# A change to a kernel

A Trainium2 kernel in Tile for eight cores. Each change is traced through the code before it is run; then its result is given, and at the end why.

## The inputs

From the reference program:

~~~python
kernel_name = 'mk_seq_postln_d1_jaxref_r4_b829c3'
~~~

The reference program's inputs, by name, type and shape, before any split over the cores:

~~~text
L0_attn_x: bfloat16 [8, 512, 256]
L0_attn_norm1_w: bfloat16 [256]
L0_attn_norm1_b: bfloat16 [256]
L0_attn_gate_w: bfloat16 [256, 512]
L0_attn_gate_b: bfloat16 [512]
L0_attn_state_w: bfloat16 [256, 256]
L0_attn_state_b: bfloat16 [256]
L0_attn_out_w: bfloat16 [256, 256]
L0_attn_out_b: bfloat16 [256]
L0_attn_norm2_w: bfloat16 [256]
L0_attn_norm2_b: bfloat16 [256]
L0_attn_mlp_w1: bfloat16 [256, 1024]
L0_attn_mlp_b1: bfloat16 [1024]
L0_attn_mlp_w2: bfloat16 [1024, 256]
L0_attn_mlp_b2: bfloat16 [256]
L0_ffn_ln_gamma: bfloat16 [256]
L0_ffn_ln_beta: bfloat16 [256]
L0_ffn_abel_w: bfloat16 [256, 256]
L0_ffn_abel_b: bfloat16 [256]
L0_ffn_moe_gate_w: bfloat16 [256, 8]
L0_ffn_moe_gate_b: bfloat16 [8]
L0_ffn_ew1: bfloat16 [8, 256, 512]
L0_ffn_eb1: bfloat16 [8, 512]
L0_ffn_ew2: bfloat16 [8, 512, 256]
L0_ffn_eb2: bfloat16 [8, 256]
L0_ffn_gens: bfloat16 [3, 256, 256]
L0_ffn_gc_w: bfloat16 [512, 1]
L0_ffn_gc_b: bfloat16 [1]
~~~

## The kernel

This version passes the check below.

~~~python
import math
from contextlib import ExitStack
import concourse.bass as bass
from concourse import mybir
from concourse.kernels.custom_comms.mesh import tile_mesh_allgather_device
from concourse.masks import make_identity
F32 = mybir.dt.float32
F32R = mybir.dt.float32r
BF = mybir.dt.bfloat16
I32 = mybir.dt.int32
ACT = mybir.ActivationFunctionType
OP = mybir.AluOpType
AX = mybir.AxisListType
EPS = 1e-5
NWARM = 15
NWARM2 = 10
CHUNKS = ((0,), (1, 2), (3,))
GROUPS = [list(range(8))]
def input_shard_spec():
    return {"L0_attn_x": (("core_a", "core_b", "hbm"), None, None)}
def run(*streams):
    live = [[g, n] for g, n in streams]
    while live:
        for s in list(live):
            for _ in range(s[1]):
                try:
                    next(s[0])
                except StopIteration:
                    live.remove(s)
                    break
def kernel(tc, ins, outs):
    nc = tc.nc
    I = {k.replace("L0_", ""): v for k, v in ins.items()}
    out = outs[0]
    V, S, G, T = nc.vector, nc.scalar, nc.gpsimd, nc.tensor
    with ExitStack() as st:
        const = st.enter_context(tc.sbuf_pool(name="const", bufs=1))
        work = st.enter_context(tc.sbuf_pool(name="work", bufs=2))
        psA = st.enter_context(tc.psum_pool(name="psA", bufs=2))
        psB = st.enter_context(tc.psum_pool(name="psB", bufs=2))
        psU = st.enter_context(tc.psum_pool(name="psU", bufs=2))
        psX = st.enter_context(tc.psum_pool(name="psX", bufs=1))
        psC = st.enter_context(tc.psum_pool(name="psC", bufs=1))
        def ct(name, shape, dt=F32):
            return const.tile(shape, dt, name=name, tag=name)
        def wt(name, shape, dt=F32, bufs=None, tag=None):
            return work.tile(shape, dt, name=name, tag=tag or name, bufs=bufs)
        def bank(pool, dt=F32, shape=(128, 2, 256)):
            tag = {id(psA): "A", id(psB): "B", id(psU): "U", id(psX): "X", id(psC): "C"}[id(pool)]
            return pool.tile(list(shape), dt, name="bank" + tag, tag=tag)
        xb = ct("xb", [128, 4, 256], BF)
        xsrc = I["attn_x"][0].rearrange("(t p) d -> p t d", p=128)
        nc.sync.dma_start(out=xb[:, 0:2, :], in_=xsrc[:, 0:2, :])
        nc.sync.dma_start(out=xb[:, 2:4, :], in_=xsrc[:, 2:4, :])
        sw_b = ct("sw_b", [128, 2, 256], BF)
        S.dma_start(out=sw_b[:], in_=I["attn_state_w"].rearrange("(k p) n -> p k n", p=128))
        cols = {}
        def vec_rows(name, keys, eng):
            t = ct(name, [64, 128], BF)
            r = 0
            for key, n in keys:
                src = I[key]
                src = src.rearrange("e (m p) -> (e m) p", p=128) if len(src.shape) == 2 else src.rearrange("(m p) -> m p", p=128)
                eng.dma_start(out=t[r:r + n, :], in_=src)
                cols[key] = (name, r)
                r += n
            return t, r
        vE, nE = vec_rows("vrowE", (("attn_norm1_w", 2), ("attn_norm1_b", 2), ("attn_gate_b", 4), ("attn_state_b", 2)), nc.sync)
        def wr(key, k, n):
            t = ct("w_" + key, [128, k, n], F32R)
            G.dma_start(out=t[:], in_=I[key].rearrange("(k p) n -> p k n", p=128))
            return t
        def wb(src, name, k, n, eng=nc.sync):
            t = ct("w_" + name, [128, k, n], BF)
            eng.dma_start(out=t[:], in_=src.rearrange("(k p) n -> p k n", p=128))
            return t
        gw_b = wb(I["attn_gate_w"], "gate_b16", 2, 512, S)
        idb = ct("idb", [128, 128], BF)
        make_identity(nc, idb[:])
        idf = ct("idf", [128, 128], F32)
        make_identity(nc, idf[:])
        state_w = ct("w_attn_state_w", [128, 2, 256], F32R)
        gate_w = ct("w_attn_gate_w", [128, 2, 512], F32R)
        out_w = ct("w_attn_out_w", [128, 2, 256], F32R)
        G.tensor_copy(gate_w[:, 0, :], gw_b[:, 0, :])
        G.tensor_copy(gate_w[:, 1, :], gw_b[:, 1, :])
        G.tensor_copy(state_w[:], sw_b[:])
        pid = nc.sync.partition_id()
        gi = nc.sync.snap(pid % 3)
        gh = nc.sync.snap((pid // 3) % 2)
        gen = ct("gen", [128, 2, 256], BF)
        for k in range(2):
            r0 = gh * 128 if k == 0 else 128 - gh * 128
            for q in range(2):
                c0 = gh * 128 if q == 0 else 128 - gh * 128
                nc.sync.dma_start(out=gen[:, k, q * 128:(q + 1) * 128],
                                  in_=I["ffn_gens"][bass.ds(gi, 1), bass.ds(r0, 128), bass.ds(c0, 128)].rearrange("o p n -> p (o n)"))
        ow_b = wb(I["attn_out_w"], "out_b16", 2, 256)
        G.tensor_copy(out_w[:], ow_b[:])
        brow = ct("brow", [128, 264], BF)
        V.memset(brow[:], 0.0)
        def row(dst, key):
            nc.sync.dma_start(out=dst, in_=I[key].rearrange("(o n) -> o n", o=1))
        row(brow[0:1, 0:256], "attn_out_b")
        row(brow[1:2, 0:256], "attn_mlp_b2")
        mlp_w1 = wb(I["attn_mlp_w1"], "mlp1", 2, 1024)
        vL, nL = vec_rows("vrowL", (("attn_norm2_w", 2), ("attn_norm2_b", 2), ("attn_mlp_b1", 8), ("ffn_ln_gamma", 2),
                                    ("ffn_ln_beta", 2), ("ffn_eb1", 32)), nc.sync)
        mlp_w2 = wb(I["attn_mlp_w2"], "mlp2", 8, 256)
        ew1 = ct("ew1", [128, 8, 2, 512], BF)
        ew2 = ct("ew2", [128, 8, 4, 256], BF)
        def ld_e1(e):
            nc.sync.dma_start(out=ew1[:, e:e + 2].rearrange("p e k n -> p (e k) n"), in_=I["ffn_ew1"][e:e + 2].rearrange("e (k p) n -> p (e k) n", p=128))
        def ld_e2(e):
            nc.sync.dma_start(out=ew2[:, e:e + 2].rearrange("p e k n -> p (e k) n"), in_=I["ffn_ew2"][e:e + 2].rearrange("e (k p) n -> p (e k) n", p=128))
        mg_b = wb(I["ffn_moe_gate_w"], "mg_b16", 2, 8)
        moe_gw = ct("moe_gw", [128, 2, 8], F32R)
        G.tensor_copy(moe_gw[:], mg_b[:])
        abel_w = wb(I["ffn_abel_w"], "abel", 2, 256)
        row(brow[32:33, 256:264], "ffn_moe_gate_b")
        row(brow[32:33, 0:256], "ffn_abel_b")
        ld_e1(0)
        eb2 = ct("eb2", [128, 256], BF)
        V.memset(eb2[:], 0.0)
        nc.sync.dma_start(out=eb2[0:8, :], in_=I["ffn_eb2"][:, :])
        gcw = ct("gcw", [128, 512], BF)
        nc.sync.dma_start(out=gcw[:], in_=I["ffn_gc_w"].rearrange("a b -> (a b)").rearrange("(o n) -> o n", o=1).to_broadcast([128, 512]))
        gcb = ct("gcb", [128, 1], BF)
        nc.sync.dma_start(out=gcb[:], in_=I["ffn_gc_b"].rearrange("(o n) -> o n", o=1).to_broadcast([128, 1]))
        ld_e2(0)
        for e in (2, 4, 6):
            ld_e1(e)
            ld_e2(e)
        sel = {}
        for nm, r0, r1 in (("out", 0, 1), ("out_mlp", 0, 2), ("ffn", 32, 33)):
            sel[nm] = ct("sel_" + nm, [128, 128], BF)
            V.memset(sel[nm][:], 0.0)
            V.memset(sel[nm][r0:r1, :], 1.0)
        id2 = ct("id2", [128, 128], BF)
        V.tensor_scalar(id2[:], idb[:], 2.0, None, op0=OP.mult)
        warm = ct("warm", [128, 1], F32)
        V.memset(warm[:], 0.0)
        epst = ct("epst", [128, 1], F32)
        V.memset(epst[:], EPS)
        def table(name, after):
            ld = S.preload_act_table_set(name)
            for a in after:
                tc.add_manual_dep(ld.ins, a.ins.name, mybir.DependencyInfo(mybir.DependencyClass.NoSync, mybir.DependencyReason.DATA), reason="table order")
            return ld
        def behind(inst, ld):
            tc.add_manual_dep(inst.ins, ld.ins.name, mybir.DependencyInfo(mybir.DependencyClass.NoSync, mybir.DependencyReason.DATA), reason="table order")
        ld0 = table("natural_log_exp_and_others", [])
        mhalf = ct("mhalf", [128, 4], F32)
        G.memset(mhalf[:], -0.5)
        om = ct("om", [128, 128], F32)
        V.memset(om[:], 1.0)
        wz = ct("wz", [128, 256], BF)
        V.memset(wz[:], 0.0)
        iota = ct("iota", [128, 8], F32)
        G.iota(iota[:], pattern=[[1, 8]], base=0, channel_multiplier=0, allow_small_or_imprecise_dtypes=True)
        vecs = {}
        def make_vec(name, rows, n):
            p = bank(psA, BF, (128, 64))
            T.transpose(p[:, :n], rows[:n, :], idb[:n, :n])
            v = ct("v" + name, [128, n], F32)
            V.tensor_copy(v[:], p[:, :n])
            vecs[name] = v
        def col(key, m, n=1):
            name, r = cols[key]
            return vecs[name][:, r + m:r + m + n]
        tab = [ld0]
        ldg = []
        def stats(mv, j, src, tag):
            bs = wt("bs" + tag, [128, 6], bufs=4)
            V.bn_stats(bs[:], src)
            V.bn_aggr(mv[:, j, :], bs[:])
        def rstd_of(mv, n, tag, act=False):
            rs = wt("rs" + tag, [128, n])
            if act:
                behind(S.activation(rs[:], mv[:, :, 1], ACT.Ln, bias=epst[:]), tab[-1])
                last = S.activation(rs[:], rs[:], ACT.Exp, scale=-0.5)
                if tag == "2":
                    ldg.append(table("gelu_and_others", [last]))
            else:
                V.tensor_scalar(rs[:], mv[:, :, 1], EPS, None, op0=OP.add)
                G.tensor_tensor(rs[:], rs[:], mhalf[:, 0:n], op=OP.pow)
            return rs
        def negmul(mv, rs, j, tag):
            t = wt("nm" + tag, [128, 1], bufs=4)
            V.scalar_tensor_tensor(t[:], mv[:, j, 0:1], -1.0, rs, op0=OP.mult, op1=OP.mult)
            return t
        ybuf = ct("ybuf", [128, 2, 512], F32R)
        def front():
            wp = bank(psC, shape=(128, 256))
            for _ in range(NWARM):
                T.matmul(wp[:], lhsT=wz[:, 0:128], rhs=wz[:], start=True, stop=True)
            xtp = bank(psA, BF, (128, 2, 512))
            for t in range(4):
                for f in range(2):
                    xtr = T.transpose(xtp[:, f, t * 128:(t + 1) * 128], xb[:, t, f * 128:(f + 1) * 128], idb[:])
            wp = bank(psB, shape=(128, 256))
            for i in range(NWARM2):
                w = T.matmul(wp[:], lhsT=wz[:, 0:128], rhs=wz[:], start=True, stop=True)
                if i == 0:
                    behind(w, xtr)
            mv = wt("mv1", [128, 4, 2])
            for t in range(4):
                stats(mv, t, xb[:, t, :], "1")
            rs = rstd_of(mv, 4, "1", act=True)
            xT = wt("xT", [128, 2, 512], BF, bufs=1)
            for f in range(2):
                S.copy(xT[:, f, :], xtp[:, f, :])
            make_vec("vrowE", vE, nE)
            wneg = wt("wneg", [128, 2])
            jw = wt("jw", [128, 256], BF, bufs=1)
            for k in range(2):
                S.activation(jw[:], sw_b[:, k, :], ACT.Copy, scale=-1.0 / 256, accum_out=wneg[:, k:k + 1])
            vv = wt("vv", [128, 2, 2])
            V.tensor_tensor(vv[:, :, 0], col("attn_norm1_w", 0, 2), wneg[:], op=OP.mult)
            vhl = wt("vhl", [128, 2, 2], BF)
            V.tensor_copy(vhl[:, :, 0], vv[:, :, 0])
            V.tensor_tensor(vhl[:, :, 1], vv[:, :, 0], vhl[:, :, 0], op=OP.subtract)
            bw = wt("bw", [128, 2])
            V.tensor_tensor(bw[:], col("attn_norm1_b", 0, 2), wneg[:], op=OP.mult)
            V.scalar_tensor_tensor(vv[:, :, 1], col("attn_state_b", 0, 2), 1.0 / 256, bw[:], op0=OP.mult, op1=OP.subtract)
            scp = bank(psU, shape=(128, 2))
            for k in range(2):
                T.matmul(scp[:], lhsT=om[:], rhs=vv[:, k, :], start=k == 0, stop=k == 1)
            sc = wt("sc", [128, 2])
            V.tensor_copy(sc[:], scp[:])
            zrp = bank(psU, shape=(128, 4, 2))
            for t in range(4):
                for k in range(2):
                    T.matmul(zrp[:, t, :], lhsT=xT[:, k, t * 128:(t + 1) * 128], rhs=vhl[:, k, :], start=k == 0, stop=k == 1)
            zr = wt("zr", [128, 4])
            V.tensor_reduce(zr[:], zrp[:], axis=AX.X, op=OP.add)
            V.scalar_tensor_tensor(zr[:], mv[:, :, 0], sc[:, 0:1], zr[:], op0=OP.mult, op1=OP.subtract)
            V.tensor_tensor(zr[:], zr[:], rs[:], op=OP.mult)
            zc = wt("zc", [128, 4])
            V.tensor_scalar(zc[:], zr[:], sc[:, 1:2], 40.0, op0=OP.add, op1=OP.min)
            behind(S.activation(zc[:], zc[:], ACT.Exp), ld0)
            S.activation(zc[:], zc[:], ACT.Ln, bias=1.0)
            dd = wt("dd", [128, 2, 4])
            V.scalar_tensor_tensor(dd[:, 0, :], zr[:], sc[:, 1:2], zc[:], op0=OP.add, op1=OP.max)
            last = S.activation(dd[:, 1, :], dd[:, 0, :], ACT.Exp, scale=-1.0)
            lds = table("silu_and_others", [last])
            xn = wt("xn", [128, 4, 256], bufs=1)
            for t in range(4):
                if t != 1:
                    V.tensor_scalar(xn[:, t, :], xb[:, t, :], mv[:, t, 0:1], rs[:, t:t + 1], op0=OP.subtract, op1=OP.mult)
                else:
                    nm = negmul(mv, rs[:, t:t + 1], t, "1")
                    S.activation(xn[:, t, :], xb[:, t, :], ACT.Identity, bias=nm[:], scale=rs[:, t:t + 1])
            tps = [bank(psA, shape=(128, 512)) for _ in range(2)]
            xnT = wt("xnT", [128, 2, 512], F32R, bufs=1)
            for h in range(2):
                sl = slice(h * 256, h * 256 + 256)
                for f in range(2):
                    for t in (2 * h, 2 * h + 1):
                        T.transpose(tps[f][:, t * 128:(t + 1) * 128], xn[:, t, f * 128:(f + 1) * 128], idf[:])
                S.activation(xnT[:, 0, sl], tps[0][:, sl], ACT.Identity, bias=col("attn_norm1_b", 0), scale=col("attn_norm1_w", 0))
                V.tensor_scalar(xnT[:, 1, sl], tps[1][:, sl], col("attn_norm1_w", 1), col("attn_norm1_b", 1), op0=OP.mult, op1=OP.add)
            dlb, dAb = bank(psX, shape=(128, 512)), bank(psC, shape=(128, 512))
            for q, p in enumerate((dlb, dAb)):
                for t in range(4):
                    T.matmul(p[:, t * 128:(t + 1) * 128], lhsT=dd[:, q, t:t + 1].to_broadcast([128, 128]), rhs=idf[:], start=True, stop=True)
            yield
            dls = wt("dls", [128, 512], bufs=1)
            S.copy(dls[:], dlb[:])
            silus = []
            gt = wt("gt", [128, 2, 512], bufs=1)
            gg = wt("gg", [128, 2, 512], F32R, bufs=1)
            for m in range(4):
                gp = bank(psU, shape=(128, 512))
                for k in range(2):
                    T.matmul(gp[:], lhsT=gate_w[:, k, m * 128:(m + 1) * 128], rhs=xnT[:, k, :], start=k == 0, stop=k == 1)
                silus.append(S.activation((gt if m < 2 else gg)[:, m % 2, :], gp[:], ACT.Silu, bias=col("attn_gate_b", m)))
                behind(silus[-1], lds)
            xg = wt("xg", [128, 2, 512], F32R, bufs=1)
            for m in range(2):
                V.tensor_tensor(xg[:, m, :], xnT[:, m, :].bitcast(F32), gt[:, m, :], op=OP.mult)
            yield
            ups, bps = [], []
            for dst, src in ((ups, xg), (bps, gg)):
                for m in range(2):
                    p = bank(psU if len(ups) < 2 else psB, shape=(128, 512))
                    for k in range(2):
                        T.matmul(p[:], lhsT=state_w[:, k, m * 128:(m + 1) * 128], rhs=src[:, k, :], start=k == 0, stop=k == 1)
                    dst.append(p)
            tab.append(table("natural_log_exp_and_others", silus))
            yield
            v = wt("v", [128, 2, 512], bufs=1, tag="xn")
            ud = wt("ud", [128, 2, 512], bufs=1, tag="gt")
            fr.update(v=v, ud=ud, ups=ups, bps=bps, dls=dls, dAb=dAb)
            yield
        fr = {}
        def scan(c):
            v, ud, ups, bps, dls, dAb = (fr[k] for k in ("v", "ud", "ups", "bps", "dls", "dAb"))
            tl = CHUNKS[c]
            a, b = tl[0] * 128, tl[-1] * 128 + 128
            sl = slice(a, b)
            for m in range(2):
                V.scalar_tensor_tensor(ud[:, m, sl], ups[m][:, sl], col("attn_state_b", m), dls[:, sl], op0=OP.add, op1=OP.mult)
            for m in range(2):
                V.scalar_tensor_tensor(v[:, m, sl], bps[m][:, sl], col("attn_state_b", m), ud[:, m, sl], op0=OP.add, op1=OP.mult)
                init = 0.0 if c == 0 else ybuf[:, m, a - 1:a].bitcast(F32)
                V.tensor_tensor_scan(ybuf[:, m, sl], dAb[:, sl], v[:, m, sl], init, op0=OP.mult, op1=OP.add)
            if c == 0:
                make_vec("vrowL", vL, nL)
            yield
        st_ = [dict() for _ in CHUNKS]
        def x1_into(p, t, last):
            T.matmul(p, lhsT=(idb if last else id2)[:], rhs=xb[:, t, :], start=True, stop=False)
            T.matmul(p, lhsT=sel["out" if last else "out_mlp"][:], rhs=brow[:, 0:256], start=False, stop=False)
            for k in range(2):
                T.matmul(p, lhsT=ybuf[:, k, t * 128:(t + 1) * 128], rhs=out_w[:, k, :], start=False, stop=last and k == 1)
        def normalize(dst, src, mv, rs, j, tag):
            if j % 2 == 0:
                V.tensor_scalar(dst, src, mv[:, j, 0:1], rs, op0=OP.subtract, op1=OP.mult)
            else:
                nm = negmul(mv, rs, j, tag)
                S.activation(dst, src, ACT.Identity, bias=nm[:], scale=rs)
        def pre(c):
            d, tl = st_[c], CHUNKS[c]
            n = len(tl)
            N = n * 128
            pp = (psA, psB)[c % 2]
            x1 = bank(pp, shape=(128, n, 256))
            mv = wt("mv2", [128, n, 2])
            for j in range(n):
                x1_into(x1[:, j, :], tl[j], True)
                stats(mv, j, x1[:, j, :], "2")
            rs = rstd_of(mv, n, "2", act=c == 0)
            yield
            x2 = wt("x2", [128, n, 256], BF, bufs=1)
            for j in range(n):
                normalize(x2[:, j, :], x1[:, j, :], mv, rs[:, j:j + 1], j, "2")
            tp = bank(pp, BF, (128, 2, N))
            for f in range(2):
                for j in range(n):
                    T.transpose(tp[:, f, j * 128:(j + 1) * 128], x2[:, j, f * 128:(f + 1) * 128], idb[:])
            yield
            x2T = wt("x2T", [128, 2, N], BF)
            S.activation(x2T[:, 0, :], tp[:, 0, :], ACT.Identity, bias=col("attn_norm2_b", 0), scale=col("attn_norm2_w", 0))
            V.tensor_scalar(x2T[:, 1, :], tp[:, 1, :], col("attn_norm2_w", 1), col("attn_norm2_b", 1), op0=OP.mult, op1=OP.add)
            yield
            hT = wt("hT", [128, 8, N], BF, bufs=1)
            q = 4 // n
            for h in range(8 // q):
                hp = bank(pp, shape=(128, q, N))
                for mm in range(q):
                    m = q * h + mm
                    for k in range(2):
                        T.matmul(hp[:, mm, :], lhsT=mlp_w1[:, k, m * 128:(m + 1) * 128], rhs=x2T[:, k, :], start=k == 0, stop=k == 1)
                for mm in range(q):
                    m = q * h + mm
                    behind(S.activation(hT[:, m, :], hp[:, mm, :], ACT.Gelu, bias=col("attn_mlp_b1", m)), ldg[0])
                yield
            s = bank(pp, shape=(128, n, 256))
            mv = wt("mv3%d" % c, [128, n, 2], bufs=1)
            for j in range(n):
                x1_into(s[:, j, :], tl[j], False)
                for k in range(8):
                    T.matmul(s[:, j, :], lhsT=hT[:, k, j * 128:(j + 1) * 128], rhs=mlp_w2[:, k, :], start=False, stop=k == 7)
                stats(mv, j, s[:, j, :], "3")
                yield
            rs = wt("rs3%d" % c, [128, 2, n], bufs=1)
            V.tensor_scalar(rs[:, 0, :], mv[:, :, 1], 1.0 + EPS, EPS * EPS, op0=OP.mult, op1=OP.add)
            V.tensor_scalar(rs[:, 1, :], mv[:, :, 1], EPS, None, op0=OP.add)
            for i in range(2):
                G.tensor_tensor(rs[:, i, :], rs[:, i, :], mhalf[:, 0:n], op=OP.pow)
            xf = wt("xf%d" % c, [128, n, 256], bufs=1)
            for j in range(n):
                normalize(xf[:, j, :], s[:, j, :], mv, rs[:, 0, j:j + 1], j, "3")
            yield
            tp = bank(pp, shape=(128, 2, N))
            for f in range(2):
                for j in range(n):
                    T.transpose(tp[:, f, j * 128:(j + 1) * 128], xf[:, j, f * 128:(f + 1) * 128], idf[:])
            yield
            xfT = wt("xfT", [128, 2, N], F32R, bufs=1)
            xfb = wt("xfb%d" % c, [128, 2, N], BF, bufs=1)
            for f in range(2):
                V.tensor_scalar(xfb[:, f, :], tp[:, f, :], col("ffn_ln_gamma", f), col("ffn_ln_beta", f), op0=OP.mult, op1=OP.add)
                S.activation(xfT[:, f, :], tp[:, f, :], ACT.Identity, bias=col("ffn_ln_beta", f), scale=col("ffn_ln_gamma", f))
            d.update(xfb=xfb)
            yield
            lp = bank(pp, shape=(128, n, 8))
            for j in range(n):
                T.matmul(lp[:, j, :], lhsT=sel["ffn"][:], rhs=brow[:, 256:264], start=True, stop=False)
                for k in range(2):
                    T.matmul(lp[:, j, :], lhsT=xfT[:, k, j * 128:(j + 1) * 128], rhs=moe_gw[:, k, :], start=False, stop=k == 1)
            lg = wt("lg", [128, n, 8])
            V.tensor_copy(lg[:], lp[:])
            m8 = wt("m8", [128, n, 8])
            i8 = wt("i8", [128, n, 8], mybir.dt.uint32)
            for j in range(n):
                V.max(m8[:, j, :], lg[:, j, :])
                V.max_index(i8[:, j, :], m8[:, j, :], lg[:, j, :])
            w12 = wt("w12", [128, n, 2])
            V.tensor_tensor(w12[:, :, 0], m8[:, :, 0], m8[:, :, 1], op=OP.subtract)
            V.tensor_tensor(w12[:, :, 1], m8[:, :, 1], m8[:, :, 0], op=OP.subtract)
            S.activation(w12[:], w12[:], ACT.Tanh, scale=0.5)
            fi = wt("fi", [128, n, 2])
            V.tensor_copy(fi[:], i8[:, :, 0:2])
            V.tensor_scalar(w12[:], w12[:], 0.5, 0.5, op0=OP.mult, op1=OP.add)
            W = wt("W%d" % c, [128, n, 128], BF, bufs=1)
            V.memset(W[:], 0.0)
            wa = wt("wa", [128, n, 2, 8])
            for j in range(n):
                for q2 in range(2):
                    V.tensor_scalar(wa[:, j, q2, :], iota[:], fi[:, j, q2:q2 + 1], w12[:, j, q2:q2 + 1], op0=OP.is_equal, op1=OP.mult)
            V.tensor_tensor(W[:, :, 0:8], wa[:, :, 0, :], wa[:, :, 1, :], op=OP.add)
            yield
            wbc = wt("wbc%d" % c, [128, 8, N], BF, bufs=1)
            wT = bank(pp, BF, (128, N))
            for j in range(n):
                T.transpose(wT[:, j * 128:(j + 1) * 128], W[:, j, :], idb[:])
            WT = wt("WT%d" % c, [128, N], BF, bufs=1)
            V.tensor_copy(WT[:], wT[:])
            d.update(wbc=wbc, WT=WT)
            for e0 in range(0, 8, q):
                wp = bank(pp, shape=(128, q, N))
                for ee in range(q):
                    for j in range(n):
                        T.matmul(wp[:, ee, j * 128:(j + 1) * 128], lhsT=W[:, j, e0 + ee:e0 + ee + 1].to_broadcast([128, 128]),
                                 rhs=idb[:], start=True, stop=True)
                if e0 // q % 2 == 0:
                    V.tensor_copy(wbc[:, e0:e0 + q, :], wp[:])
                else:
                    S.copy(wbc[:, e0:e0 + q, :], wp[:])
                yield
            rs2 = wt("rs2%d" % c, [128, n], bufs=1)
            irs = wt("irs", [128, n])
            V.reciprocal(irs[:], rs[:, 0, :])
            V.scalar_tensor_tensor(rs2[:], rs[:, 1, :], 2.0, irs[:], op0=OP.mult, op1=OP.mult)
            ap_ = bank(pp, shape=(128, n, 256))
            for j in range(n):
                T.matmul(ap_[:, j, :], lhsT=sel["ffn"][:], rhs=brow[:, 0:256], start=True, stop=False)
                for k in range(2):
                    T.matmul(ap_[:, j, :], lhsT=xfb[:, k, j * 128:(j + 1) * 128], rhs=abel_w[:, k, :], start=False, stop=k == 1)
            ab = wt("ab%d" % c, [128, n, 256], bufs=1)
            S.activation(ab[:], ap_[:], ACT.Gelu)
            yield
            abg = wt("abg%d" % c, [128, n], bufs=1)
            junk = wt("junk", [128, 256], bufs=1)
            for j in range(n):
                V.scalar_tensor_tensor(junk[:], ab[:, j, :], 0.5, gcw[:, 0:256], op0=OP.mult, op1=OP.mult, accum_out=abg[:, j:j + 1])
            gb2 = wt("gb2%d" % c, [128, n], bufs=1)
            V.scalar_tensor_tensor(gb2[:], gcb[:].to_broadcast([128, n]), 0.5, abg[:], op0=OP.mult, op1=OP.add)
            base = wt("base%d" % c, [128, n, 256], bufs=1)
            for j in range(n):
                V.scalar_tensor_tensor(base[:, j, :], xf[:, j, :], rs2[:, j:j + 1], ab[:, j, :], op0=OP.mult, op1=OP.add)
            d.update(ab=ab, gb2=gb2, base=base)
            yield
        def experts(c):
            d, n = st_[c], len(CHUNKS[c])
            N = n * 128
            q = 4 // n
            def l1(e):
                h = wt("h", [128, 4, N], BF, bufs=3)
                for g in range(4 // q):
                    up = bank(psU, shape=(128, q, N))
                    for mm in range(q):
                        m = q * g + mm
                        for k in range(2):
                            T.matmul(up[:, mm, :], lhsT=ew1[:, e, k, m * 128:(m + 1) * 128], rhs=d["xfb"][:, k, :], start=k == 0, stop=k == 1)
                    for mm in range(q):
                        m = q * g + mm
                        S.activation(h[:, m, :], up[:, mm, :], ACT.Gelu, bias=col("ffn_eb1", 4 * e + m))
                return h
            def scale(e, h):
                hs = wt("hs", [128, 4, N], BF, bufs=3)
                V.tensor_tensor(hs[:], h[:], d["wbc"][:, e, :].unsqueeze(1).to_broadcast([128, 4, N]), op=OP.mult)
                return hs
            h = l1(0)
            yield
            for e in range(8):
                hs = scale(e, h)
                if e < 7:
                    h = l1(e + 1)
                    yield
                if e == 0:
                    acc = bank(psC, shape=(128, 2, N))
                    d["acc"] = acc
                    for m in range(2):
                        T.matmul(acc[:, m, :], lhsT=eb2[:, m * 128:(m + 1) * 128], rhs=d["WT"][:], start=m == 0, stop=False, skip_group_check=True)
                for m in range(2):
                    for k in range(4):
                        T.matmul(acc[:, m, :], lhsT=ew2[:, e, k, m * 128:(m + 1) * 128], rhs=hs[:, k, :], start=False,
                                 stop=e == 7 and k == 3, skip_group_check=True)
                yield
        def esb(name, dt=F32R, bufs=1):
            return work.tile([128, 2, 256], dt, name=name, tag=name, bufs=bufs)
        def ebank():
            return bank(psX)
        def eprod(lT, rr, pool=None):
            p = bank(pool) if pool is not None else ebank()
            for m in range(2):
                for k in range(2):
                    T.matmul(p[:, m, :], lhsT=lT[:, k, m * 128:(m + 1) * 128], rhs=rr[:, k, :], start=k == 0, stop=k == 1)
            return p
        def etrans(src, dst, pool=None):
            p = bank(pool) if pool is not None else ebank()
            s32 = src[:].bitcast(F32)
            for a in range(2):
                for b in range(2):
                    T.transpose(p[:, a, b * 128:(b + 1) * 128], s32[:, b, a * 128:(a + 1) * 128], idf[:])
            S.copy(dst[:], p[:])
        def evac(dst, p, scale=1.0):
            V.tensor_scalar(dst[:, 0, :], p[:, 0, :], scale, None, op0=OP.mult)
            S.mul(dst[:, 1, :], p[:, 1, :], scale)
        every = ct("every", [128, 8, 256], F32)
        def expm_mine():
            NS = 4
            q = 2.0 ** -NS
            cf = [1.0 / math.factorial(k) for k in range(8)]
            A = esb("eA")
            G.tensor_copy(A[:], gen[:])
            AT = esb("eAT")
            p = bank(psX, BF, (128, 2, 256))
            for a in range(2):
                for b in range(2):
                    T.transpose(p[:, a, b * 128:(b + 1) * 128], gen[:, b, a * 128:(a + 1) * 128], idb[:])
            S.copy(AT[:], p[:])
            kI = ct("kI", [128, 8, 128], F32R)
            for k, c in enumerate(cf):
                G.tensor_scalar(kI[:, k, :], idf[:], c * q if k % 4 == 1 else c, None, op0=OP.mult)
            B2, B2T, B3, B4T = (esb(n) for n in ("eB2", "eB2T", "eB3", "eB4T"))
            evac(B2, eprod(AT, A), q * q)
            evac(B2T, eprod(A, AT), q * q)
            evac(B3, eprod(AT, B2), q)
            evac(B4T, eprod(B2, B2T))
            yield
            def poly(pm, m, k0, first):
                for i, src in ((1, A), (2, B2), (3, B3)):
                    T.matmul(pm, lhsT=kI[:, k0 + i, :], rhs=src[:, m, :], start=first and i == 1, stop=False, skip_group_check=True)
                T.matmul(pm[:, m * 128:(m + 1) * 128], lhsT=kI[:, k0, :], rhs=kI[:, 0, :], start=False, stop=True, skip_group_check=True)
            Tm = esb("eT")
            p = ebank()
            for m in range(2):
                poly(p[:, m, :], m, 4, True)
            evac(Tm, p)
            yield
            E = esb("eE", bufs=2)
            p = ebank()
            for m in range(2):
                for k in range(2):
                    T.matmul(p[:, m, :], lhsT=B4T[:, k, m * 128:(m + 1) * 128], rhs=Tm[:, k, :], start=k == 0, stop=False, skip_group_check=True)
                poly(p[:, m, :], m, 0, False)
            evac(E, p)
            ET = esb("eET", bufs=2)
            etrans(E, ET)
            yield
            for i in range(NS - 1):
                F, FT = esb("eE", bufs=2), esb("eET", bufs=2)
                evac(F, eprod(ET, E))
                evac(FT, eprod(E, ET))
                E, ET = F, FT
                yield
            p = ebank()
            fin = esb("eFin", F32)
            for k in range(2):
                T.matmul(p[:, 0, :], lhsT=ET[:, k, 0:128], rhs=E[:, k, :], start=k == 0, stop=k == 1)
            V.tensor_copy(fin[:, 0, :], p[:, 0, :])
            tile_mesh_allgather_device(tc, every[:], fin[:, 0, :], "R p f -> S p R f", replica_groups=GROUPS)
        R = ct("R", [128, 2, 258], F32R)
        def rot():
            Er = []
            for i in range(3):
                t = esb(("eB2", "eB2T", "eB3")[i])
                G.tensor_copy(t[:, 0, :], every[:, i, :])
                for q in range(2):
                    G.tensor_copy(t[:, 1, q * 128:(q + 1) * 128], every[:, i + 3, (1 - q) * 128:(2 - q) * 128])
                Er.append(t)
            yield
            E1T, E0T, M = esb("eA"), esb("eB4T"), esb("eT")
            etrans(Er[1], E1T, psX)
            yield
            etrans(Er[0], E0T, psX)
            yield
            V.tensor_copy(M[:], eprod(E1T, Er[2], psX)[:])
            yield
            p = eprod(E0T, M, psX)
            S.copy(R[:, :, 0:256], p[:])
            rg = wt("rg", [128, 2, 2])
            V.memset(rg[:], 0.0)
            jk = wt("junk", [128, 256], bufs=1)
            for k in range(2):
                V.scalar_tensor_tensor(jk[:], R[:, k, 0:256].bitcast(F32), 1.0, gcw[:, 256:512], op0=OP.mult, op1=OP.mult, accum_out=rg[:, k, 0:1])
            V.tensor_copy(R[:, :, 256:258], rg[:])
            yield
        def tail(c):
            d, tl = st_[c], CHUNKS[c]
            n = len(tl)
            N = n * 128
            mT = wt("mT", [128, 2, N], F32R, bufs=1)
            V.tensor_copy(mT[:, 0, :], d["acc"][:, 0, :])
            S.copy(mT[:, 1, :], d["acc"][:, 1, :])
            yield
            r = wt("r", [128, n, 256], bufs=1)
            th = wt("th", [128, n])
            mv = wt("mv5", [128, n, 2])
            for j in range(n):
                rp = bank(psX, shape=(128, 258))
                for k in range(2):
                    T.matmul(rp[:], lhsT=mT[:, k, j * 128:(j + 1) * 128], rhs=R[:, k, :], start=k == 0, stop=k == 1)
                S.activation(th[:, j:j + 1], rp[:, 256:257], ACT.Tanh, bias=d["gb2"][:, j:j + 1], scale=0.5)
                V.tensor_tensor(r[:, j, :], rp[:, 0:256], d["ab"][:, j, :], op=OP.subtract)
                gq = wt("gq", [128, 1])
                V.tensor_scalar(gq[:], th[:, j:j + 1], 0.5, 0.5, op0=OP.mult, op1=OP.add)
                V.scalar_tensor_tensor(r[:, j, :], r[:, j, :], gq[:], d["base"][:, j, :], op0=OP.mult, op1=OP.add)
                stats(mv, j, r[:, j, :], "5")
                yield
            rs = rstd_of(mv, n, "5")
            o = wt("o", [128, n, 256], BF)
            for j in range(n):
                normalize(o[:, j, :], r[:, j, :], mv, rs[:, j:j + 1], j, "5")
            yield
            allo = ct(f"allo{c}", [128, 8, n * 256], BF)
            tile_mesh_allgather_device(tc, allo[:], o[:].rearrange("p t d -> p (t d)"), "R p f -> S p R f", replica_groups=GROUPS)
            for j in range(n):
                a = tl[j] * 128
                nc.sync.dma_start(out=out[:, a:a + 128, :].rearrange("r p d -> p r d"), in_=allo[:, :, j * 256:(j + 1) * 256])
            yield
        for g in (front(), scan(0), pre(0), scan(1), scan(2), pre(1), expm_mine(), experts(0), pre(2), rot(), tail(0), experts(1), tail(1), experts(2), tail(2)):
            run((g, 1))
~~~

## The check

Each version is built for the chip and then run in the instruction-level simulator with its race detector on. The run must end, and the outputs must be finite and agree with the reference within bounds. A version can fail by a data race, a semaphore race, a deadlock, NaN or inf, wrong values, a read of memory that it has not written, or a refusal by the build. The simulator fills memory that was never written with NaN and refuses most reads of bytes that still belong to an earlier tile. Tile gives a tile its slot at its first write; tiles of one tag take their slots in the order in which the code first writes them, while other ready work may be reordered; a deadlock over slots is found when the kernel is built.

## Change 1, to the kernel above

~~~diff
--- before.py
+++ after.py
@@ -156,6 +156,10 @@
         V.memset(om[:], 1.0)
         wz = ct("wz", [128, 256], BF)
         V.memset(wz[:], 0.0)
+        zero2 = ct("zero2", [128, 2], F32)
+        V.memset(zero2[:], 0.0)
+        nI = ct("nI", [128, 128], F32R)
+        G.tensor_scalar(nI[:], idf[:], -0.5, None, op0=OP.mult)
         iota = ct("iota", [128, 8], F32)
         G.iota(iota[:], pattern=[[1, 8]], base=0, channel_multiplier=0, allow_small_or_imprecise_dtypes=True)
         vecs = {}
@@ -178,12 +182,9 @@
             rs = wt("rs" + tag, [128, n])
             if act:
                 behind(S.activation(rs[:], mv[:, :, 1], ACT.Ln, bias=epst[:]), tab[-1])
-                last = S.activation(rs[:], rs[:], ACT.Exp, scale=-0.5)
-                if tag == "2":
-                    ldg.append(table("gelu_and_others", [last]))
+                S.activation(rs[:], rs[:], ACT.Exp, scale=-0.5)
             else:
-                V.tensor_scalar(rs[:], mv[:, :, 1], EPS, None, op0=OP.add)
-                G.tensor_tensor(rs[:], rs[:], mhalf[:, 0:n], op=OP.pow)
+                G.scalar_tensor_tensor(rs[:], mv[:, :, 1], EPS, mhalf[:, 0:n], op0=OP.add, op1=OP.pow)
             return rs
         def negmul(mv, rs, j, tag):
             t = wt("nm" + tag, [128, 1], bufs=4)
@@ -287,7 +288,7 @@
                     for k in range(2):
                         T.matmul(p[:], lhsT=state_w[:, k, m * 128:(m + 1) * 128], rhs=src[:, k, :], start=k == 0, stop=k == 1)
                     dst.append(p)
-            tab.append(table("natural_log_exp_and_others", silus))
+            ldg.append(table("gelu_and_others", silus))
             yield
             v = wt("v", [128, 2, 512], bufs=1, tag="xn")
             ud = wt("ud", [128, 2, 512], bufs=1, tag="gt")
@@ -330,7 +331,7 @@
             for j in range(n):
                 x1_into(x1[:, j, :], tl[j], True)
                 stats(mv, j, x1[:, j, :], "2")
-            rs = rstd_of(mv, n, "2", act=c == 0)
+            rs = rstd_of(mv, n, "2")
             yield
             x2 = wt("x2", [128, n, 256], BF, bufs=1)
             for j in range(n):
@@ -366,9 +367,8 @@
                 yield
             rs = wt("rs3%d" % c, [128, 2, n], bufs=1)
             V.tensor_scalar(rs[:, 0, :], mv[:, :, 1], 1.0 + EPS, EPS * EPS, op0=OP.mult, op1=OP.add)
-            V.tensor_scalar(rs[:, 1, :], mv[:, :, 1], EPS, None, op0=OP.add)
-            for i in range(2):
-                G.tensor_tensor(rs[:, i, :], rs[:, i, :], mhalf[:, 0:n], op=OP.pow)
+            G.tensor_tensor(rs[:, 0, :], rs[:, 0, :], mhalf[:, 0:n], op=OP.pow)
+            G.scalar_tensor_tensor(rs[:, 1, :], mv[:, :, 1], EPS, mhalf[:, 0:n], op0=OP.add, op1=OP.pow)
             xf = wt("xf%d" % c, [128, n, 256], bufs=1)
             for j in range(n):
                 normalize(xf[:, j, :], s[:, j, :], mv, rs[:, 0, j:j + 1], j, "3")
@@ -439,19 +439,21 @@
                 T.matmul(ap_[:, j, :], lhsT=sel["ffn"][:], rhs=brow[:, 0:256], start=True, stop=False)
                 for k in range(2):
                     T.matmul(ap_[:, j, :], lhsT=xfb[:, k, j * 128:(j + 1) * 128], rhs=abel_w[:, k, :], start=False, stop=k == 1)
-            ab = wt("ab%d" % c, [128, n, 256], bufs=1)
-            S.activation(ab[:], ap_[:], ACT.Gelu)
+            abr = wt("ab%d" % c, [128, n, 258], F32R, bufs=1)
+            ab = abr[:].bitcast(F32)
+            S.activation(abr[:, :, 0:256], ap_[:], ACT.Gelu)
+            V.tensor_copy(abr[:, :, 256:258], zero2[:].unsqueeze(1).to_broadcast([128, n, 2]))
             yield
             abg = wt("abg%d" % c, [128, n], bufs=1)
             junk = wt("junk", [128, 256], bufs=1)
             for j in range(n):
-                V.scalar_tensor_tensor(junk[:], ab[:, j, :], 0.5, gcw[:, 0:256], op0=OP.mult, op1=OP.mult, accum_out=abg[:, j:j + 1])
+                V.scalar_tensor_tensor(junk[:], ab[:, j, 0:256], 0.5, gcw[:, 0:256], op0=OP.mult, op1=OP.mult, accum_out=abg[:, j:j + 1])
             gb2 = wt("gb2%d" % c, [128, n], bufs=1)
             V.scalar_tensor_tensor(gb2[:], gcb[:].to_broadcast([128, n]), 0.5, abg[:], op0=OP.mult, op1=OP.add)
             base = wt("base%d" % c, [128, n, 256], bufs=1)
             for j in range(n):
-                V.scalar_tensor_tensor(base[:, j, :], xf[:, j, :], rs2[:, j:j + 1], ab[:, j, :], op0=OP.mult, op1=OP.add)
-            d.update(ab=ab, gb2=gb2, base=base)
+                V.scalar_tensor_tensor(base[:, j, :], xf[:, j, :], rs2[:, j:j + 1], ab[:, j, 0:256], op0=OP.mult, op1=OP.add)
+            d.update(abr=abr, gb2=gb2, base=base)
             yield
         def experts(c):
             d, n = st_[c], len(CHUNKS[c])
@@ -507,7 +509,10 @@
                 for b in range(2):
                     T.transpose(p[:, a, b * 128:(b + 1) * 128], s32[:, b, a * 128:(a + 1) * 128], idf[:])
             S.copy(dst[:], p[:])
-        def evac(dst, p, scale=1.0):
+        def evac(dst, p, scale=1.0, act=False):
+            if act:
+                S.mul(dst[:], p[:], scale)
+                return
             V.tensor_scalar(dst[:, 0, :], p[:, 0, :], scale, None, op0=OP.mult)
             S.mul(dst[:, 1, :], p[:, 1, :], scale)
         every = ct("every", [128, 8, 256], F32)
@@ -527,10 +532,10 @@
             for k, c in enumerate(cf):
                 G.tensor_scalar(kI[:, k, :], idf[:], c * q if k % 4 == 1 else c, None, op0=OP.mult)
             B2, B2T, B3, B4T = (esb(n) for n in ("eB2", "eB2T", "eB3", "eB4T"))
-            evac(B2, eprod(AT, A), q * q)
-            evac(B2T, eprod(A, AT), q * q)
-            evac(B3, eprod(AT, B2), q)
-            evac(B4T, eprod(B2, B2T))
+            evac(B2, eprod(AT, A), q * q, True)
+            evac(B2T, eprod(A, AT), q * q, True)
+            evac(B3, eprod(AT, B2), q, True)
+            evac(B4T, eprod(B2, B2T), 1.0, True)
             yield
             def poly(pm, m, k0, first):
                 for i, src in ((1, A), (2, B2), (3, B3)):
@@ -582,7 +587,7 @@
             V.tensor_copy(M[:], eprod(E1T, Er[2], psX)[:])
             yield
             p = eprod(E0T, M, psX)
-            S.copy(R[:, :, 0:256], p[:])
+            S.mul(R[:, :, 0:256], p[:], 0.5)
             rg = wt("rg", [128, 2, 2])
             V.memset(rg[:], 0.0)
             jk = wt("junk", [128, 256], bufs=1)
@@ -595,21 +600,19 @@
             n = len(tl)
             N = n * 128
             mT = wt("mT", [128, 2, N], F32R, bufs=1)
-            V.tensor_copy(mT[:, 0, :], d["acc"][:, 0, :])
-            S.copy(mT[:, 1, :], d["acc"][:, 1, :])
+            V.tensor_copy(mT[:], d["acc"][:])
             yield
             r = wt("r", [128, n, 256], bufs=1)
             th = wt("th", [128, n])
             mv = wt("mv5", [128, n, 2])
             for j in range(n):
                 rp = bank(psX, shape=(128, 258))
+                T.matmul(rp[:], lhsT=nI[:], rhs=d["abr"][:, j, :], start=True, stop=False)
                 for k in range(2):
-                    T.matmul(rp[:], lhsT=mT[:, k, j * 128:(j + 1) * 128], rhs=R[:, k, :], start=k == 0, stop=k == 1)
-                S.activation(th[:, j:j + 1], rp[:, 256:257], ACT.Tanh, bias=d["gb2"][:, j:j + 1], scale=0.5)
-                V.tensor_tensor(r[:, j, :], rp[:, 0:256], d["ab"][:, j, :], op=OP.subtract)
-                gq = wt("gq", [128, 1])
-                V.tensor_scalar(gq[:], th[:, j:j + 1], 0.5, 0.5, op0=OP.mult, op1=OP.add)
-                V.scalar_tensor_tensor(r[:, j, :], r[:, j, :], gq[:], d["base"][:, j, :], op0=OP.mult, op1=OP.add)
+                    T.matmul(rp[:], lhsT=mT[:, k, j * 128:(j + 1) * 128], rhs=R[:, k, :], start=False, stop=k == 1)
+                S.activation(th[:, j:j + 1], rp[:, 256:257], ACT.Tanh, bias=d["gb2"][:, j:j + 1])
+                V.tensor_tensor(r[:, j, :], rp[:, 0:256], d["base"][:, j, :], op=OP.add)
+                V.scalar_tensor_tensor(r[:, j, :], rp[:, 0:256], th[:, j:j + 1], r[:, j, :], op0=OP.mult, op1=OP.add)
                 stats(mv, j, r[:, j, :], "5")
                 yield
             rs = rstd_of(mv, n, "5")
@@ -623,5 +626,5 @@
                 a = tl[j] * 128
                 nc.sync.dma_start(out=out[:, a:a + 128, :].rearrange("r p d -> p r d"), in_=allo[:, :, j * 256:(j + 1) * 256])
             yield
-        for g in (front(), scan(0), pre(0), scan(1), scan(2), pre(1), expm_mine(), experts(0), pre(2), rot(), tail(0), experts(1), tail(1), experts(2), tail(2)):
+        for g in (front(), scan(0), pre(0), scan(1), scan(2), expm_mine(), pre(1), experts(0), pre(2), rot(), tail(0), experts(1), tail(1), experts(2), tail(2)):
             run((g, 1))
~~~

### Trace

1. The diff, hunk by hunk.
 - a) New const tiles `zero2` [128,2] F32 (V memset) and `nI` [128,128] F32R (G, `idf` times -0.5).
 - b) `rstd_of`: the act path no longer loads the gelu table. The other path becomes one `G.scalar_tensor_tensor` with add, then pow.
 - c) `front`: after the silus, gelu is loaded instead of the ln/exp set; it fills `ldg`, not `tab`.
 - d) `pre`: `rstd_of(mv, n, "2")` takes the G path for every chunk.
 - e) `rs3`: plane 0 stays V then G pow; plane 1 is one G instruction.
 - f) `ab%d` becomes F32R [128,n,258], with columns 256:258 zeroed; readers use a bitcast view.
 - g) `evac` gains `act`; four evacuations in `expm_mine` go wholly to S.
 - h) `R` is stored at 0.5.
 - i) `tail`: one copy for `mT`; an `nI` matmul joins the `rp` group; the gate arithmetic is rewritten.
 - j) `expm_mine()` moves before `pre(1)`.

2. Hunk a. `G.tensor_scalar(nI[:], idf[:], -0.5, None, op0=OP.mult)` comes after `make_identity(nc, idf[:])`, so the source is written. It has the form of `kI`, SBUF to SBUF, with no PSUM operand, which the Trainium skill forbids to GpSimd. `zero2` is fully set by its memset. Growth is 512 + 8 bytes per partition before padding.

3. Hunk b, operands. For chunk 1, `mv` is [128,2,2], `mv[:, :, 1]` is [128,2], `mhalf[:, 0:2]` is [128,2] and `rs` is [128,2]. All are SBUF F32. The value is (var + EPS) to the power -0.5, equal to the two removed instructions. Writer of `mv[:, :, 1]`: `V.bn_aggr(mv[:, j, :], bs[:])` for each j in range(n), so every j is written and Tile makes G wait. `mhalf` is memset to -0.5 on four columns and n is at most 2. Is the instruction accepted on GpSimd with pow? The code already runs pow there through `tensor_tensor`. The Trainium skill does not say whether the scalar-tensor-tensor form is taken; this stays a residual risk of refusal, not a finding.

4. Hunk c, table order. An activation missing from the active set gives a wrong smooth result without a fault, as the Trainium skill's ScalarE page warns. Which Exp or Ln can fall after the gelu load? In `front`, the first Ln is behind `tab[-1]`, which is `ld0`, and its Exp reads `rs`. That `rs` feeds `zr`, then `zc`, whose Exp and Ln feed `dd[:, 0, :]`, whose Exp is `last`. `lds` waits for `last`, each silu is `behind(silus[-1], lds)`, and the gelu load depends on all four silus. So every Exp and Ln precedes both later loads.

5. Are there users of ln/exp left later? `pre` formerly called with `act=c == 0`; now none does. `rstd_of(mv, n, "5")` is on G. Remaining ACT functions later are Gelu, Tanh, Identity and copies. Gelu and Tanh already ran under `gelu_and_others` in the passing text, and copy and identity are filler in all sets. `ldg[0]` is appended when `front()` runs, before `pre(0)` reads it.

6. Can an unguarded Gelu run before the load? `S.activation(abr[:, :, 0:256], ap_[:], ACT.Gelu)` reads `ap_`, made from `xfb`, which descends from `s`, from `hT`, and each `hT` Gelu is `behind(..., ldg[0])`. Expert Gelus read `up`, also made from `xfb`. The Tanh in `w12` descends from the same. That closes through data. No cycle arises: the load waits only on silus, and nothing before the silus waits on the load.

7. Hunk e. `rs[:, 0, :]` is written by V, then raised in place by G; `rs[:, 1, :]` is written by G from `mv`. The later `V.reciprocal(irs[:], rs[:, 0, :])` and the `rs[:, 1, :]` read see the same values as before.

8. Hunk f. `abr` columns 0:256 come from the Gelu, columns 256:258 from `zero2[:].unsqueeze(1).to_broadcast([128, n, 2])`, shape [128,n,2] on both sides. Together they cover all 258 columns, so the matmul rhs `abr[:, j, :]` reads no NaN. Row j starts at byte 1032j, a multiple of 4. Both writers write the F32R tile itself, so the matmul operand is produced in its dtype. The view `ab` is an AP sliced as `ab[:, j, 0:256]`, [128,256], matching `gcw[:, 0:256]` and `xf`. `d["ab"]` has no remaining reader; `tail` uses `d["abr"]`. Growth is 8n bytes per chunk, 32 in all before padding.

9. Hunk g. `S.mul(dst[:], p[:], scale)` reads [128,2,256] PSUM, one 2 KiB bank, and writes the F32R tile of the same shape. Scales are q*q, q*q, q and 1.0, as before. `eprod` and `ebank` take psX with one slot: each product's read is issued before the next bank's first write, so the slot is freed in code order.

10. Hunk h and the gate. Old: th = tanh(0.5·y·g + gb2), r = (0.5·th + 0.5)(y − ab) + base. New `R` is 0.5·R. `rg` is accumulated from the halved R, so column 256 is 0.5·y·g, and the Tanh drops `scale=0.5`. `abr` columns 256:258 are zero, so `nI` adds nothing there. Columns 0:256 are 0.5·y − 0.5·ab = 0.5(y − ab). Then r = rp + base, and r = rp·th + r = 0.5(y − ab)(1 + th) + base. The two forms agree. `gb2` still carries 0.5·gcb + 0.5·ab·g. `nI` is diagonal, so its transpose as lhsT changes nothing.

11. The `rp` group: the `nI` matmul has `start=True, stop=False`, k=0 has `start=False`, and k=1 has `stop=True`. All three write the same [128,258], 1032 bytes in one bank. The Trainium skill's PSUM page gives overwrite on the first and add on the rest; no second group is open in that bank. Both DVE reads take one PSUM input (`rp`) with SBUF `base` or `r`; `th` is a [128,1] SBUF pointer scalar. The in-place `r` has the same pattern for input and output. ACT and V both read `rp`; Tile's same-bank serialisation orders them.

12. Can the shorter `tail` leave a stale `rp`? psX has bufs=1. For j=1 the `nI` matmul is the first write of the next `rp`, so it waits for the Tanh and the V readers of the previous one. `mT[:]` from `d["acc"][:]` is [128,2,N] on both sides, at most 2 KiB.

13. Hunk j, slots. `expm_mine` uses psX and tags `eA`, `eAT`, `eB*`, `eT`, `eE`, `eET`, `eFin`; `pre(1)` uses psB and its own tags, so they share no slot. The previous psX tile is `dlb`, released by `S.copy(dls[:], dlb[:])` in `front`. `rot` still comes after both, reusing `eB2`, `eB2T`, `eB3`, `eA`, `eB4T` and `eT` once the expm readers finish. psB's two `bps` banks are last read in `scan(2)`, still before `pre(1)`. The gathers keep their order: expm, then tails 0, 1 and 2. No new wait closes a loop.

14. Precision: `ab` now rounds to F32R in the difference and in `base`, a small error next to the bf16 output `o`, and F32R already carries `R` and `mT`.

15. Weighing: no race, stale read or slot cycle was found, and the algebra closes. The riskiest new access is the `nI` matmul over all 258 columns, closed by `V.tensor_copy(abr[:, :, 256:258], ...)`. The remaining doubt is the build's acceptance of the G three-operand form. The forecast is a pass.

Verdict before the run: it passes the check (chance of passing: 82 in 100).

### Result

The version was refused by the build.

~~~text
ValueError: I-411: Engine Pool is invalid for TensorScalarPtr instruction. Must be DVE. A scalar_tensor_tensor runs only on the Vector engine (DVE), and the compiler refuses the program. Use nc.vector.scalar_tensor_tensor
~~~

## Trying a fix

The message refuses a `scalar_tensor_tensor` placed on Pool: the build lowers it to TensorScalarPtr, which only the Vector engine may run. It names no source line, but change 1 put two such calls on `G`: `rs[:]` in `rstd_of` and `rs[:, 1, :]` in `pre`. Every other `scalar_tensor_tensor` in the kernel is on `V`. Step 3 left this open as a residual risk, reasoning from pow in `G.tensor_tensor`; that shows pow is taken, not the three-operand form. Both calls need (var + EPS) to the power -0.5 through forms that Pool accepts. Moving them whole to `V` would put pow on an engine where the kernel never runs it. A `G.tensor_scalar` add, then the old `G.tensor_tensor` pow, keeps the work on Pool as the change wanted, with no Vector instruction.

~~~diff
--- before.py
+++ after.py
@@ -185,5 +185,6 @@
                 S.activation(rs[:], rs[:], ACT.Exp, scale=-0.5)
             else:
-                G.scalar_tensor_tensor(rs[:], mv[:, :, 1], EPS, mhalf[:, 0:n], op0=OP.add, op1=OP.pow)
+                G.tensor_scalar(rs[:], mv[:, :, 1], EPS, None, op0=OP.add)
+                G.tensor_tensor(rs[:], rs[:], mhalf[:, 0:n], op=OP.pow)
             return rs
         def negmul(mv, rs, j, tag):
@@ -369,5 +370,6 @@
             V.tensor_scalar(rs[:, 0, :], mv[:, :, 1], 1.0 + EPS, EPS * EPS, op0=OP.mult, op1=OP.add)
             G.tensor_tensor(rs[:, 0, :], rs[:, 0, :], mhalf[:, 0:n], op=OP.pow)
-            G.scalar_tensor_tensor(rs[:, 1, :], mv[:, :, 1], EPS, mhalf[:, 0:n], op0=OP.add, op1=OP.pow)
+            G.tensor_scalar(rs[:, 1, :], mv[:, :, 1], EPS, None, op0=OP.add)
+            G.tensor_tensor(rs[:, 1, :], rs[:, 1, :], mhalf[:, 0:n], op=OP.pow)
             xf = wt("xf%d" % c, [128, n, 256], bufs=1)
             for j in range(n):
~~~

No `scalar_tensor_tensor` is left on `G`. `G.tensor_scalar` with an immediate already writes `kI`, and the pow line is the passing kernel's own. Both instructions start at partition 0 on SBUF tiles, and Tile orders the in-place read. No tile is added. The remaining risk is a fault that the refusal hid, such as the F32R `abr` operand with its bitcast view, or the moved `expm_mine()`; the trace found none there, so a pass is likely. Chance of passing: 86 in 100.

The patched version passed the check.

The run confirms that the two `G.scalar_tensor_tensor` calls were the fault and that `G.tensor_scalar` with an add is accepted on Pool; it showed no second fault, and the patched version was not run on a chip. For the check the patch cures the fault. It gives up the fusion, two Pool instructions for one, but keeps the work off `V`. Neither hunk was run alone.

## Why change 1 failed

The rule that decides the case is the message's own: the opcode is tied to one engine, whatever its operands, values and order. Before the change a split protected these lines: `V.tensor_scalar` added EPS and `G.tensor_tensor` raised to the power, so no fused instruction was issued on Pool. The build refused the program, so nothing reached a chip.

On a chip. The build refuses this version, so no program exists and nothing reaches a chip.

The trace in hindsight. Step 3 went wrong. It quoted no rule for the opcode on its engine, called the matter "a residual risk of refusal, not a finding", and step 15 still forecast a pass.

The printed code held a hint: all uses before the change, such as `V.scalar_tensor_tensor(t[:], mv[:, j, 0:1], -1.0, rs, op0=OP.mult, op1=OP.mult)`, stand on the Vector engine, while G carried only `tensor_copy`, `tensor_scalar`, `tensor_tensor`, `memset` and `iota` as direct compute calls. The old two-instruction form, with V adding and G raising, was a second hint. Neither proves the ban; the message does.

Step 7 repeated the omission: it compared values for `rs[:, 1, :]` and never asked whether G may issue that instruction. Step 3's statement that the value equals the two removed instructions is sound arithmetic, but did not decide the case. The patched version keeps that arithmetic, with both the add and the power on G.

To carry over. When a change puts a `scalar_tensor_tensor` on `nc.gpsimd`, whether by fusing two instructions or by moving one, check the opcode against the engine, not only the ALU operations and operands. By the build's message this opcode belongs to the Vector engine alone.
